# A change to a kernel

A Trainium2 kernel in raw Bass. Each change is traced through the code before it is run; then its result is given, and at the end why.

## The inputs

From the reference program:

~~~python
kernel_name = 'mk_adaln_attn_ffn_d2_seqx_r4_b45e8d'
~~~

The reference program's inputs, by name, type and shape:

~~~text
x: float32 [4, 512, 256]
cond_64: float32 [4, 64]
fside_16xSxS_0: float32 [16, 512, 512]
mask_BxS_bf1: bool [4, 512]
mask_BxS_bk0: bool [4, 512]
L0_cond_g_norm: float32 [256]
L0_cond_Wq: float32 [256, 1024]
L0_cond_Wkv: float32 [256, 128]
L0_cond_q_scale: float32 [64]
L0_cond_k_scale: float32 [64]
L0_cond_null_attn_bias: float32 [16]
L0_cond_w0: float32 [1, 256]
L0_cond_b0: float32 [256]
L0_cond_g0: float32 [256]
L0_cond_w1: float32 [256, 256]
L0_cond_b1: float32 [256]
L0_cond_g1: float32 [256]
L0_cond_w2: float32 [256, 16]
L0_cond_b2: float32 [16]
L0_cond_Wout: float32 [1024, 256]
L0_cond_g_out: float32 [256]
L0_attn_wq: float32 [256, 256]
L0_attn_wk: float32 [256, 256]
L0_attn_wv: float32 [256, 256]
L0_attn_wo: float32 [256, 256]
L0_cond2_wt: float32 [8, 256]
L0_cond2_wg: float32 [8, 64]
L0_cond2_w_gate: float32 [8, 256, 128]
L0_cond2_w_up: float32 [8, 256, 128]
L0_cond2_w_down: float32 [8, 128, 256]
L0_cond2_sw_gate: float32 [256, 256]
L0_cond2_sw_up: float32 [256, 256]
L0_cond2_sw_down: float32 [256, 256]
L0_ffn_w1_w: float32 [1024, 256]
L0_ffn_w1_s: float32 [1024]
L0_ffn_w2_w: float32 [1024, 256]
L0_ffn_w2_s: float32 [1024]
L0_ffn_h1_w: float32 [1024, 1024]
L0_ffn_h1_s: float32 [1024]
L0_ffn_h2_w: float32 [1024, 1024]
L0_ffn_h2_s: float32 [1024]
L0_ffn_w3_w: float32 [256, 1024]
L0_ffn_w3_s: float32 [256]
L1_cond_g_in: float32 [256]
L1_cond_null_attn_bias: float32 [16]
L1_cond_Wq: float32 [256, 1024]
L1_cond_Wkv: float32 [256, 128]
L1_cond_Wo: float32 [1024, 256]
L1_cond_g_out: float32 [256]
L1_attn_wq: float32 [256, 256]
L1_attn_bq: float32 [256]
L1_attn_wk: float32 [256, 256]
L1_attn_bk: float32 [256]
L1_attn_wv: float32 [256, 256]
L1_attn_bv: float32 [256]
L1_attn_wo: float32 [256, 256]
L1_attn_bo: float32 [256]
L1_cond2_wt: float32 [8, 256]
L1_cond2_wg: float32 [8, 64]
L1_cond2_w_gate: float32 [8, 256, 128]
L1_cond2_w_up: float32 [8, 256, 128]
L1_cond2_w_down: float32 [8, 128, 256]
L1_cond2_sw_gate: float32 [256, 256]
L1_cond2_sw_up: float32 [256, 256]
L1_cond2_sw_down: float32 [256, 256]
L1_ffn_attention_mask: float32 [4, 1, 1024, 1024]
L1_ffn_position_ids: int32 [4, 1024]
L1_ffn_router_w: float32 [256, 1]
L1_ffn_router_b: float32 [1]
L1_ffn_wq: float32 [256, 256]
L1_ffn_wk: float32 [256, 256]
L1_ffn_wv: float32 [256, 256]
L1_ffn_wo: float32 [256, 256]
L1_ffn_w1: float32 [256, 1024]
L1_ffn_w2: float32 [1024, 256]
L1_ffn_ln1: float32 [256]
L1_ffn_ln2: float32 [256]
~~~

## The kernel

This version passes the check below. Parts that the changes do not touch are left out, as marked.

~~~python
from contextlib import ExitStack
import numpy as np
import concourse.bass as bass
from concourse import mybir
ALU = mybir.AluOpType
ACT = mybir.ActivationFunctionType
AX = mybir.AxisListType
F32 = mybir.dt.float32
BF16 = mybir.dt.bfloat16
U8 = mybir.dt.uint8
F32R = mybir.dt.float32r
I32 = mybir.dt.int32
U32 = mybir.dt.uint32
P = 128
B = 4
S = 512
# ... lines 17 to 19 left out
H = 16
# ... lines 21 to 37 left out
        self.engine, self.sem, self.n = engine, sem, 0
# ... lines 39 to 71 left out
        ins = dve.bn_stats(st[:, t, :], src(t))
    link(ins)
    for t in range(tiles):
        ins = dve.bn_aggr(mv[:, t, :], st[:, t, :])
# ... lines 76 to 83 left out
def cond_tiles(nc, ctx, layer):
    sb = lambda n, s, d=F32: ctx.enter_context(nc.sbuf_tensor(f"ca{layer}_" + n, s, d))
# ... lines 86 to 97 left out
    w.update({
# ... lines 99 to 101 left out
        "sc": sb("sc", [P, 4]), "qr": sb("qr", [P, 2, DH]),
# ... lines 103 to 105 left out
def load_cond(sp, a, w, tmp, sm):
# ... lines 107 to 110 left out
    for half in range(2):
        part = slice(half * DH, half * DH + DH)
# ... lines 113 to 123 left out
    link = Chain(dve, sm["cw_chain"])
# ... lines 125 to 133 left out
def spread_null_value(engine, w):
    for half in range(2):
        part = slice(half * DH, half * DH + DH)
# ... lines 137 to 143 left out
def key_sums(dve, w, prod, c):
    for s in range(SETS):
        ins = dve.tensor_reduce(w["wn"][:, c, :].rearrange("p (j c) -> p j c", j=4)[:, :, 2 * s:2 * s + 2],
                                prod[:, 512 * s:512 * s + 512].rearrange("p (j e d) -> p j e d", j=4, d=DH), AX.X, ALU.add)
    return ins
def table_tiles(pr, pt, Q1):
    spare = [pt[:, :, :, :].rearrange("p e t k -> p (e t k)"), pr[:, :, :, :].rearrange("p a e k -> p (a e k)"),
# ... lines 151 to 159 left out
    r.update(w1=take(1, DC, D), w2=take(1, DC, H), tab=take(1, NPOS)[0:H], b2=take(1, 1)[0:H])
    r.update(st=take(1, NP, 6), mv=take(1, NP, 2), ve=take(1, NP), rstd=take(1, NP))
    r.update(xst=take(1, B * NT, 6), xve=take(1, B * NT), square=take(1, DH))
    r.update(prod0=take(2, INNER), prod1=take(2, INNER), selectors=take(2, MC, P))
# ... lines 164 to 171 left out
def cond_attention(nc, env, w, layer, later=None, gated=None):
    L0 = layer == 0
    X, PS, ident, a, hTs = env["X"], env["PS"], env["ident"], env["dram"], env["hTs"]
    U = MC * NT
    N = B * U
    with ExitStack() as ctx:
        sb = lambda n, s, d=F32: ctx.enter_context(nc.sbuf_tensor(f"cb{layer}_" + n, s, d))
        sm = Sems(ctx, nc, COND_SEMS + (TABLE_SEMS if L0 else ""))
# ... lines 180 to 192 left out
        pr, pt = sb("pr", [P, 2, 2, S]), sb("pt", [P, 2, NT, S])
        if L0:
            sc = sb("sc", [P, 3, 2, S])
# ... lines 196 to 201 left out
            r = table_tiles(pr, pt, QT[1])
# ... lines 203 to 215 left out
        def biases(v, e):
            b, u, m, t = at(v)
            return sc[:, v % 3, e, 0:width(t)] if L0 else bias[:, m % 2, e, packed(t):packed(t) + width(t)]
        def tensor_program(pe):
# ... lines 220 to 286 left out
            def scores(v):
# ... lines 288 to 295 left out
                for e in range(2):
                    part = slice(DH * e, DH * e + DH)
# ... lines 298 to 300 left out
            def turn(v):
                b, u, m, t = at(v)
                for e in range(2):
# ... lines 304 to 306 left out
                    for j in range(t + 1):
                        ins = pe.transpose(PS[:, bank, j * P:j * P + P], pr[:, v % 2, e, j * P:j * P + P], ident)
                    ins.then_inc(ring.filled(("p", v, e)), 1)
            def values(b, m):
# ... lines 311 to 315 left out
                for j in range(NT):
                    for e in range(2):
                        part = slice(DH * e, DH * e + DH)
# ... lines 319 to 493 left out
        def vector_program(dve):
            link = Chain(dve, sm["ca_chain"])
            def normalise_x(b):
                for t in range(NT):
                    i = b * NT + t
                    ins = dve.tensor_scalar(xn[:, t, :], X[:, i, :], mv[:, i, 0:1], rstd[:, i:i + 1], ALU.subtract, ALU.mult)
# ... lines 500 to 507 left out
            def keys_values(b):
# ... lines 509 to 514 left out
                if L0:
                    link(dve.tensor_tensor(k2[:, :, :], k, k, ALU.mult))
                    dve.tensor_reduce(ks[:, :], k2[:, :, :], AX.X, ALU.add).then_inc(sm["ca_ks"], 1)
# ... lines 518 to 592 left out
            def null_difference(b):
                dve.wait_ge(sm["ca_D"], U * (b + 1))
                dve.tensor_tensor(pn[:, :, :], nm[:, b % 2], sneg[:, b % 2], ALU.subtract).then_inc(sm["ca_pd"], 1)
# ... lines 596 to 611 left out
            def out_normalised(b):
                dve.wait_ge(sm["ca_ostd"], b + 1)
                link(dve.reciprocal(orstd[:, :], ove[:, :]))
                for t in range(NT):
                    ins = dve.tensor_scalar(ob[:, t, :], ob[:, t, :], omv[:, t, 0:1], orstd[:, t:t + 1], ALU.subtract,
# ... lines 617 to 623 left out
            def last_normalised(t):
                dve.wait_ge(sm["ca_ostd"], B + t)
                link(dve.reciprocal(orstd[:, t:t + 1], ove[:, t:t + 1]))
                dve.tensor_scalar(ob[:, t, :], ob[:, t, :], omv[:, t, 0:1], orstd[:, t:t + 1], ALU.subtract,
# ... lines 628 to 632 left out
            def block_sums(b, c):
                ring.wait_emptied(dve, ("h", b, c))
                dve.tensor_reduce(gated["sums"][:, c, b, :], hTs[:, b * DC + c, :].rearrange("p (n k) -> p n k", k=64), AX.X, ALU.add)
            def last_row_statistics():
                for t in range(NT):
                    ins = dve.bn_stats(st[:, t, :], X[:, (B - 1) * NT + t, :])
# ... lines 639 to 648 left out
            def hidden_rows(layer):
# ... lines 650 to 652 left out
                for t in range(NP):
                    dve.scalar_tensor_tensor(out=r["h"][:, t, :], in0=r["h"][:, t, :], scalar=r["mv"][:, t, 0:1],
                                             in1=r["g1" if layer else "g0"], op0=ALU.subtract,
# ... lines 656 to 666 left out
            def row_statistics(lo, hi, loaded):
                dve.wait_ge(sm[loaded], 16)
                for i in range(lo, hi):
                    ins = dve.bn_stats(r["xst"][:, i, :], X[:, i, :])
# ... lines 671 to 675 left out
            def null_key_square():
# ... lines 677 to 680 left out
                dve.tensor_reduce(w["sc"][:, 1:2], r["square"], AX.X, ALU.add).then_inc(sm["cw_sum"], 1)
            def null_key():
                dve.wait_ge(sm["cw_root"], 1)
                link(dve.tensor_scalar(w["sc"][:, 2:3], w["sc"][:, 2:3], 1e-12, None, ALU.max))
                link(dve.reciprocal(w["sc"][:, 3:4], w["sc"][:, 2:3]))
                link(dve.tensor_scalar(w["kn"][:, :], w["kn"][:, :], w["sc"][:, 3:4], None, ALU.mult))
# ... lines 687 to 822 left out
            if later:
                dve.wait_ge(env["loads"]["kw_in"], 12 * 16)
                dve.tensor_tensor(later["bkp"][:, :, :], later["bk"][:, :].unsqueeze(2).to_broadcast([P, CH, 2]),
                                  later["parity"][:, :].unsqueeze(1).to_broadcast([P, CH, 2]), ALU.mult)
# ... lines 827 to 879 left out
        def scalar_program(act):
# ... lines 881 to 898 left out
            def exponential(v):
# ... lines 900 to 904 left out
                for e in range(2):
                    k = place(2 * m + e)
                    ins = act.activation(pr[:, v % 2, e, 0:n], biases(v, e), ACT.Exp,
# ... lines 908 to 918 left out
            def null_exponential(b):
                act.wait_ge(sm["ca_pd"], b + 1)
                act.activation(pn[:, :, :], pn[:, :, :], ACT.Exp).then_inc(sm["ca_pn"], 1)
# ... lines 922 to 950 left out
            if L0:
# ... lines 952 to 957 left out
                act.activation(w["sc"][:, 2:3], w["sc"][:, 1:2], ACT.Sqrt).then_inc(sm["cw_root"], 1)
# ... lines 959 to 1023 left out
        def sync_program(sp):
# ... lines 1025 to 1031 left out
            if L0:
# ... lines 1033 to 1037 left out
                load("xs_first", X[:, 0:NT, :], a["x"][0].rearrange("(t p) d -> p t d", p=P))
# ... lines 1039 to 1057 left out
                load("xs_in", X[:, NT:, :], a["x"][1:].rearrange("b (t p) d -> p (b t) d", p=P))
# ... lines 1059 to 1088 left out
HC = 4
# ... lines 1090 to 1093 left out
    sb = lambda n, s, d=F32: ctx.enter_context(nc.sbuf_tensor("ga_" + n, s, d))
# ... lines 1095 to 1130 left out
def gated_attention(nc, env, w):
    X, PS, ident, hTs = env["X"], env["PS"], env["ident"], env["hTs"]
    UNITS = 2 * NT
    LAST = UNITS * GROUPS
    with ExitStack() as ctx:
        sb = lambda n, s, d=F32: ctx.enter_context(nc.sbuf_tensor("gb_" + n, s, d))
        sm = Sems(ctx, nc, GATED_SEMS)
# ... lines 1138 to 1154 left out
        rows = lambda g: slice(32 * g, 32 * g + 32)
        first_bank = lambda x: 2 * (x % 2) if x < UNITS else 0
        last_bank = lambda i: 0 if i % 2 else 2
        chunk = lambda n: slice(n % HC * P, n % HC * P + P)
        heads = lambda n: slice(n % HC * HC, n % HC * HC + HC)
        spread = lambda x: x.rearrange("p t (g o d) -> p t g o d", g=HC, o=2)
        staged = {"wq": w["q8"], "wk": w["k8"]}
        def tensor_program(pe):
            def means(name):
                bank = ring.put(pe, name)
                for ch in range(DC):
                    for c in range(DC):
                        ins = pe.matmul(PS[:, bank, ch * B * NB:(ch + 1) * B * NB], w[name][:, c, ch * P:ch * P + P],
                                        hm[:, c, :, :].rearrange("p b n -> p (b n)"), start=(c == 0), stop=(c == DC - 1))
                ins.then_inc(ring.filled(name), 1)
            def block_scores(b):
                bank = ring.put(pe, ("bs", b))
                pe.wait_ge(sm["gt_kd"], b + 1)
                for ch in range(DC):
                    ins = pe.matmul(PS[0:NB, bank, ch * 2 * P:ch * 2 * P + 2 * P], qm[:, ch, b, :], kd[:, ch, :], start=True,
# ... lines 1175 to 1390 left out
        def vector_program(dve):
# ... lines 1392 to 1409 left out
            def gates(b):
# ... lines 1411 to 1418 left out
                dve.tensor_reduce(gdiag[:, :], gd[:, :, :], AX.X, ALU.add).then_inc(sm["gt_gd"], 1)
# ... lines 1420 to 1432 left out
            def block_maxima(n, i):
# ... lines 1434 to 1436 left out
                dve.tensor_reduce(bmax[:, n % 2, t, g:g + 2, 0:NB],
                                  PS[:, bank:bank + 2, :].rearrange("p g (n k) -> p g n k", k=64), AX.X, ALU.max)\
                   .then_inc(sm["gt_M"], 1)
            def maxima(n):
# ... lines 1441 to 1445 left out
                dve.tensor_reduce(negated, bmax[:, n % 2], AX.X, ALU.max, negate=True).then_inc(sm["gt_nm"], 1)
# ... lines 1447 to 1465 left out
            def chosen_blocks(n):
                bank = ring.take(dve, ("aT", n))
                most = PS[:, bank, P:P + 2]
                link(dve.tensor_reduce(most, PS[:, bank, 0:P].rearrange("p (e k) -> p e k", k=64), AX.X, ALU.max))
                dve.scalar_tensor_tensor(out=sel[:, :, :], in0=most.unsqueeze(1).to_broadcast([P, NT * HC, 2]),
# ... lines 1471 to 1491 left out
            def project_out(b, k):
                bank = ring.take(dve, ("wo", b, k))
                x = X[:, b * NT + 2 * k:b * NT + 2 * k + 2, :]
# ... lines 1495 to 1533 left out
        def scalar_program(act):
# ... lines 1535 to 1548 left out
            def gate_rows(n):
                bank = ring.take(act, ("gate", n))
                if n == 0:
                    for g in range(HC):
                        part = slice(32 * g, 32 * g + AD)
# ... lines 1554 to 1557 left out
            def project_values(b, k):
# ... lines 1559 to 1563 left out
                for o in range(2):
                    part = slice(64 * o, 64 * o + 64)
                    ins = act.activation(Vb[part, b % 2, 2 * k:2 * k + 2, :, o, :], src[part], ACT.Copy)
                ins.then_inc(ring.emptied(("v", b, k)), 1)
            def shifted(n):
                act.wait_ge(sm["gt_a"], n + 1)
                act.activation(aa[:, n % 3], aa[:, n % 3], ACT.Exp).then_inc(sm["gt_ae"], 1)
            def probabilities(n, i):
# ... lines 1572 to 1577 left out
                act.activation(pt[:, n % 2, g:g + 2, t, :], PS[:, bank:bank + 2, :], ACT.Exp)\
# ... lines 1579 to 1712 left out
NE = 8
# ... lines 1714 to 1720 left out
    sb = lambda n, s, d=F32: ctx.enter_context(nc.sbuf_tensor(f"ex{layer}_" + n, s, d))
# ... lines 1722 to 1732 left out
def load_experts(sp, a, w, sm, layer):
    pre = f"L{layer}_cond2_"
    for es, sem in ((slice(0, 2), "ex_first"), (slice(2, NE), "ex_more")):
# ... lines 1736 to 1748 left out
    sb = lambda n, s, d=F32: ctx.enter_context(nc.sbuf_tensor("ff_" + n, s, d))
# ... lines 1750 to 1774 left out
def expert_layer(nc, env, layer, wr, sel, later=None, out=None):
    L0 = layer == 0
    X, PS, ident, a = env["X"], env["PS"], env["ident"], env["dram"]
    with ExitStack() as ctx:
        sb = lambda n, s, d=F32: ctx.enter_context(nc.sbuf_tensor(f"eb{layer}_" + n, s, d))
        sm = Sems(ctx, nc, EXPERT_SEMS + (FFN_SEMS if L0 else CHOICE_SEMS))
# ... lines 1781 to 1783 left out
        lg, sc, pri, s1, s2, sc2 = (sb(n, [P, NT, NE]) for n in ("lg", "sc", "pri", "s1", "s2", "sc2"))
        mx, su, m1, m2, pm = (sb(n, [P, NT]) for n in ("mx", "su", "m1", "m2", "pm"))
# ... lines 1786 to 1825 left out
        with nc.Block() as block:
            def tensor_program(pe):
                def turn_x(b, c):
                    bank = mixed.put(pe, ("x", b, c))
                    for t in range(NT):
                        ins = pe.transpose(PS[:, bank, t * P:t * P + P], X[:, b * NT + t, c * P:c * P + P], ident)
# ... lines 1832 to 2075 left out
                def token_scores(ring, q, pair):
                    groups = (2 * pair, 2 * pair + 1)
                    banks = [ring.put(pe, ("S", q, gg)) for gg in groups]
                    if pair == 0:
                        at(("qkT", q)).wait_emptied(pe, ("qkT", q))
                    for ch in range(HC):
                        for gg, bank in zip(groups, banks):
                            part = slice(32 * gg, 32 * gg + 32)
                            ins = pe.matmul(PS[0:R, bank, ch * R:ch * R + R], qkT[part, 0, ch, :], qkT[part, 1, ch, :],
                                            start=True, stop=True, tile_position=(32 * gg, 0))
                            if ch == HC - 1:
# ... lines 2087 to 2134 left out
                def back_to_rows(ring, q):
                    for half in range(2):
                        bank = ring.put(pe, ("sc", q, half))
# ... lines 2138 to 2144 left out
                        ins.then_inc(ring.filled(("sc", q, half)), 1)
# ... lines 2146 to 2271 left out
            def vector_program(dve):
# ... lines 2273 to 2285 left out
                def route_start(b):
# ... lines 2287 to 2291 left out
                    link(dve.tensor_reduce(mx[:, :], lg[:, :, :], AX.X, ALU.max))
                    dve.tensor_tensor(lg[:, :, :], lg[:, :, :], wide(mx), ALU.subtract).then_inc(sm["ex_ready"], 1)
                def pick(scores, top, chosen):
                    link(dve.tensor_reduce(top[:, :], scores[:, :, :], AX.X, ALU.max))
                    link(dve.tensor_tensor(pri[:, :, :], scores[:, :, :], wide(top), ALU.is_equal))
                    link(dve.tensor_tensor(pri[:, :, :], pri[:, :, :], first, ALU.mult))
                    link(dve.tensor_reduce(pm[:, :], pri[:, :, :], AX.X, ALU.max))
                    link(dve.tensor_tensor(chosen[:, :, :], pri[:, :, :], wide(pm), ALU.is_equal))
                def route_first(b):
                    dve.wait_ge(sm["ex_exp"], b + 1)
                    link(dve.tensor_reduce(su[:, :], lg[:, :, :], AX.X, ALU.add))
                    link(dve.reciprocal(su[:, :], su[:, :]))
                    link(dve.tensor_tensor(sc[:, :, :], lg[:, :, :], wide(su), ALU.mult))
                    pick(sc, m1, s1)
                def route_second(b):
                    link(dve.tensor_scalar(sc2[:, :, :], s1[:, :, :], -1.0, 1.0, ALU.mult, ALU.add))
                    link(dve.tensor_tensor(sc2[:, :, :], sc2[:, :, :], sc[:, :, :], ALU.mult))
                    link(dve.tensor_tensor(sc2[:, :, :], sc2[:, :, :], s1[:, :, :], ALU.subtract))
                    pick(sc2, m2, s2)
                def route_end(b):
# ... lines 2312 to 2315 left out
                    link(dve.tensor_tensor(s1[:, :, :], s1[:, :, :], sc[:, :, :], ALU.mult))
                    dve.tensor_tensor(comb[:, :, 0:NE], s1[:, :, :], wide(m1), ALU.mult)
                    dve.tensor_tensor(comb[:, :, 32:CR], s1[:, :, :], wide(m1), ALU.mult).then_inc(sm["ex_comb"], 1)
                def copy_weights(b):
# ... lines 2320 to 2322 left out
                    dve.tensor_tensor(cT[32:CR, :], PS[32:CR, bank, :], cT[32:CR, :].bitcast(F32),
                                      ALU.subtract).then_inc(mixed.emptied(("cT", b)), 1)
# ... lines 2325 to 2348 left out
                def halves(step, j):
                    part = slice(2 * j, 2 * j + 2)
                    return [[right(step, i, n)[:, part, :] for n in range(2)] for i in range(2)], part
                def first_sums(b, step, j):
# ... lines 2353 to 2359 left out
                    dve.tensor_tensor(T1(b)[:, part, :], B_[0][1], B_[0][0], ALU.subtract).then_inc(sm["st_T1"], 1)
                    dve.wait_ge(sm["st_T1"], 2 * (2 * b + step - 1) + j + 1)
                    dve.tensor_tensor(T2[:, part, :], B_[1][1], T1(b)[:, part, :], ALU.subtract).then_inc(sm["st_T2"], 1)
                def third_sum(b, step, j):
                    B_, part = halves(step, j)
                    dve.tensor_tensor(B_[0][1], B_[1][1], B_[0][1], ALU.subtract).then_inc(sm["st_T3"], 1)
                def fourth_sum(b, step, j):
# ... lines 2367 to 2371 left out
                    dve.tensor_tensor(T4[:, part, :], B_[1][0], T2[:, part, :], ALU.subtract).then_inc(sm["st_T4"], 1)
# ... lines 2373 to 2437 left out
                def add_out(b, i):
# ... lines 2439 to 2448 left out
                    xv = X[:, b * NT + 2 * half:b * NT + 2 * half + 2, :]
                    dve.tensor_tensor(xv, xv, ot[:, :, :], ALU.add).then_inc(sm["ff_x"], 1)
                def row_statistics(b):
                    for t in range(NT):
                        ins = dve.bn_stats(later["st"][:, t, :], X[:, b * NT + t, :])
# ... lines 2454 to 2464 left out
                def own_weights():
                    choose(dve.tensor_tensor(own[:, :, :], wb[:, :].rearrange("p (t k) -> p t k", k=P),
                                             ident.unsqueeze(1).to_broadcast([P, NT, P]), ALU.mult))
                    choose(dve.tensor_reduce(wc[:, :], own[:, :, :], AX.X, ALU.add))
# ... lines 2469 to 2485 left out
                def angles():
# ... lines 2487 to 2493 left out
                    tok(dve.tensor_scalar(n[:, :, :], n[:, :, :], MAGIC, None, ALU.subtract))
# ... lines 2495 to 2527 left out
                def rope(q):
# ... lines 2529 to 2541 left out
                    dve.tensor_tensor(qp[:, :, 0:HD], ta[:, 0], tb[:, 0], ALU.subtract)
                    dve.tensor_tensor(qp[:, :, HD:AD], ta[:, 1], tb[:, 1], ALU.add).then_inc(sm["rb_rope"], 1)
                def token_scores(q):
# ... lines 2545 to 2554 left out
                    tok(dve.tensor_reduce(mxs[:, :], sT[:, :, :], AX.X, ALU.max))
                    dve.tensor_tensor(sT[:, :, :], sT[:, :, :], mxs[:, :].unsqueeze(2).to_broadcast([R, H, R]),
                                      ALU.subtract).then_inc(sm["rb_sub"], 1)
# ... lines 2558 to 2577 left out
                def kept_rows(q):
                    for t in range(q * NT, q * NT + NT):
                        ins = dve.scalar_tensor_tensor(out=Y[:, t, 0:D], in0=Y[:, t, 0:D], scalar=rest[:, t:t + 1],
                                                       in1=X[:, t, :], op0=ALU.mult, op1=ALU.add)
                    tok(ins)
                def back_to_rows(q):
                    for half in range(2):
                        item = ("sc", q, half)
# ... lines 2586 to 2602 left out
                for b in range(B if L0 else 0):
# ... lines 2604 to 2636 left out
                    if not more:
# ... lines 2638 to 2640 left out
                        done = slice(0, (B - 1) * NT)
# ... lines 2642 to 2733 left out
            def scalar_program(act):
# ... lines 2735 to 2737 left out
                def exponential(b):
                    act.wait_ge(sm["ex_ready"], b + 1)
                    act.activation(lg[:, :, :], lg[:, :, :], ACT.Exp).then_inc(sm["ex_exp"], 1)
# ... lines 2741 to 2811 left out
                def token_exponential(q):
                    act.wait_ge(sm["rb_sub"], q + 1)
                    act.activation(sT[:, :, :], sT[:, :, :], ACT.Exp).then_inc(sm["rb_exp"], 1)
# ... lines 2815 to 2910 left out
            def pool_program(pool):
                for step in (1, 2):
                    pool.wait_ge(sm[f"ff_h{step}in"], 16)
                    h = wf[f"h{step}"]
                    pool.tensor_tensor(h[:, 0:KH, S:2 * S], h[:, 0:KH, 0:S], h[:, 0:KH, S:2 * S],
                                       ALU.subtract).then_inc(sm["st_S3"], 1)
                pool.wait_ge(sm["st_S3"], 2)
                pool.wait_ge(sm["ex_rowof"], 1)
                for n in range(4 * B):
# ... lines 2920 to 2923 left out
                    pool.tensor_tensor(S2[:, :, :], left(step, x, 1, 1), left(step, x, 1, 0), ALU.subtract).then_inc(sm["st_S"], 1)
# ... lines 2925 to 2930 left out
                    pool.tensor_tensor(S4, left(step, x, 0, 1), S2[:, :, :], ALU.subtract).then_inc(sm["st_S"], 1)
# ... lines 2932 to 2941 left out
            def sync_program(sp):
# ... lines 2943 to 2947 left out
                    load_cond(sp, a, later, tmp, sm)
                else:
                    routed_loads(sp, a, wr)
                    sp.dma_start(numbers[:, :], a["c_mask_rows"]).then_inc(sm["rc_numbers"], 16)
                    for b in range(B):
                        sp.dma_start(pi[:, b, :], a["L1_ffn_position_ids"][b * P:b * P + P, :]).then_inc(sm["rc_pos"], 16)
                    o4 = out.rearrange("b (t p) d -> b p t d", p=P)
                    for b in range(B):
                        for half in range(2):
                            at(("sc", b, half)).wait_emptied(sp, ("sc", b, half))
                            t0 = 2 * half
                            sp.dma_start(o4[b][:, t0:t0 + 2, :], Y[:, b * NT + t0:b * NT + t0 + 2, 0:D])\
                              .then_inc(sm["rb_store"], 16)
                    sp.wait_ge(sm["rb_store"], 16 * 2 * B)
            block.tensor(tensor_program)
            block.vector(vector_program)
            block.scalar(scalar_program)
            block.gpsimd(pool_program if L0 else rows_of_mask)
            block.sync(sync_program)
        nc.all_engine_barrier(sems_to_clear=sm.all)
CH = 2
HR = 8
def chunked_tiles(nc, ctx):
    sb = lambda n, s, d=F32: ctx.enter_context(nc.sbuf_tensor("cc_" + n, s, d))
    w = {"wq": sb("wq", [P, DC, D]), "wk": sb("wk", [P, DC, D]), "wv": sb("wv", [P, DC, D]),
         "wo": sb("wo", [P, DC, D]), "bq": sb("bq", [P, CH]), "bk": sb("bk", [P, CH]), "bv": sb("bv", [P, D]),
         "bo": sb("bo", [P, D]), "parity": sb("parity", [P, 2]), "group": sb("group", [P, HR]),
         "head_rows": sb("head_rows", [H * NT, D]), "later": sb("later", [P, NT, NT]),
         "bkp": sb("bkp", [P, CH, 2]), "bvh": sb("bvh", [H * NT, D])}
    return w
def load_chunked(sp, a, w, sm):
    for n in ("wq", "wk", "wv", "wo"):
        sp.dma_start(w[n][:, :, :], a["L1_attn_" + n].rearrange("(c p) n -> p c n", p=P)).then_inc(sm["kw_in"], 16)
    for n in ("bv", "bo"):
        sp.dma_start(w[n][:, :], a["L1_attn_" + n].unsqueeze(0).to_broadcast([P, D])).then_inc(sm["kw_in"], 16)
    for n in ("bq", "bk"):
        sp.dma_start(w[n][:, :], a["L1_attn_" + n]).then_inc(sm["kw_in"], 16)
    for n in ("parity", "group", "head_rows"):
        sp.dma_start(w[n][:, :], a["c_" + n]).then_inc(sm["kw_in"], 16)
    sp.dma_start(w["later"][:, :, :], a["c_later"]).then_inc(sm["kw_in"], 16)
CHUNKED_SEMS = ("cc_chain cc_S cc_sub cc_exp cc_zero cc_ones cc_hm cc_hr cc_kb cc_xbo cc_isub cc_iexp cc_ai cc_vm "
                "cc_t_full0 cc_t_full1 cc_t_free0 cc_t_free1 cc_m_full0 cc_m_full1 cc_m_free0 cc_m_free1")
def chunked_attention(nc, env, w):
    X, PS, ident, hTs = env["X"], env["PS"], env["ident"], env["hTs"]
    N = B * NT
    VW = 32
    with ExitStack() as ctx:
        sb = lambda n, s, d=F32: ctx.enter_context(nc.sbuf_tensor("cd_" + n, s, d))
        sm = Sems(ctx, nc, CHUNKED_SEMS)
        q, k = sb("q", [P, 2, CH, S]), sb("k", [P, 2, CH, 2, S])
        V = sb("V", [P, 2, NT, H, VW])
        hm, hr = sb("hm", [P, B, DC, NT]), sb("hr", [P, B, DC, H, NT])
        kmb, kb = sb("kmb", [P, CH, B, NT]), sb("kb", [P, CH * B, HR, NT])
# ... lines 3001 to 3007 stand in the diff
        turned = Ring(sm, "cc_t", (4, 5))
        mixed = Ring(sm, "cc_m", (6, 7))
        bt = lambda s: divmod(s, NT)
        with nc.Block() as block:
            @block.tensor
            def _(pe):
                def project(name, b, ch):
                    bank = mixed.put(pe, (name, b, ch))
                    for c in range(DC):
                        ins = pe.matmul(PS[:, bank, :], w["w" + name][:, c, ch * P:ch * P + P], hTs[:, b * DC + c, :],
                                        start=(c == 0), stop=(c == DC - 1))
                    ins.then_inc(mixed.filled((name, b, ch)), 1)
                def project_values(b, half):
                    bank = mixed.put(pe, ("v", b, half))
                    for e in range(2):
                        t = 2 * half + e
                        for c in range(DC):
                            ins = pe.matmul(PS[:, bank, e * D:e * D + D], hTs[:, b * DC + c, t * P:t * P + P],
                                            w["wv"][:, c, :], start=(c == 0), stop=(c == DC - 1))
                    ins.then_inc(mixed.filled(("v", b, half)), 1)
                def mean_keys():
                    bank = mixed.put(pe, "km")
                    pe.wait_ge(sm["cc_hm"], 1)
                    for ch in range(CH):
                        for c in range(DC):
                            ins = pe.matmul(PS[:, bank, ch * N:ch * N + N], w["wk"][:, c, ch * P:ch * P + P], hm[:, :, c, :],
                                            start=(c == 0), stop=(c == DC - 1))
                    ins.then_inc(mixed.filled("km"), 1)
                def mean_values(b):
                    bank = mixed.put(pe, ("vm", b))
                    if b == 0:
                        pe.wait_ge(sm["cc_hr"], 1)
                    for c in range(DC):
                        ins = pe.matmul(PS[0:H * NT, bank, 0:D], hr[:, b, c].rearrange("p h j -> p (h j)"), w["wv"][:, c, :],
                                        start=(c == 0), stop=(c == DC - 1))
                    ins.then_inc(mixed.filled(("vm", b)), 1)
                def chunk_scores(b):
                    bank = mixed.put(pe, ("si", b))
                    if b == 0:
                        pe.wait_ge(sm["cc_kb"], 1)
                    mixed.wait_emptied(pe, ("q", b, 1))
                    for t in range(NT):
                        for ch in range(CH):
                            o = t * H * NT + ch * HR * NT
                            ins = pe.matmul(PS[:, bank, o:o + HR * NT], q[:, b % 2, ch, t * P:t * P + P],
                                            kb[:, ch * B + b].rearrange("p r j -> p (r j)"), start=True, stop=True)
                    ins.then_inc(mixed.filled(("si", b)), 1)
                def turn_chunk_weights(b):
                    bank = mixed.put(pe, ("aiT", b))
                    pe.wait_ge(sm["cc_ai"], b + 1)
                    for t in range(NT):
                        ins = pe.transpose(PS[0:H * NT, bank, t * P:t * P + P], ai[:, t].rearrange("p h j -> p (h j)"), ident)
                    ins.then_inc(mixed.filled(("aiT", b)), 1)
                def scores(s):
                    b, t = bt(s)
# ... lines 3063 to 3081 stand in the diff
                def values(s):
                    b, t = bt(s)
                    bank = turned.put(pe, ("A", s))
                    if t == 0:
                        mixed.wait_emptied(pe, ("v", b, 1))
                        if b == 0:
                            pe.wait_ge(sm["cc_ones"], 2)
                    for i in range(HC):
                        turned.wait_emptied(pe, ("p", s, i))
                        for g in range(HC):
                            ins = pe.matmul(PS[32 * g:32 * g + 32, bank, i * P:i * P + P], V[:, b % 2, t, HC * i + g, :],
                                            pt[:, i, g * P:g * P + P], start=True, stop=True, tile_position=(0, 32 * g))
                    ins.then_inc(turned.filled(("A", s)), 1)
                def finish(s):
                    b, t = bt(s)
                    bank = mixed.put(pe, ("R", s))
                    turned.wait_emptied(pe, ("A", s))
                    for i in range(HC):
                        ins = pe.transpose(PS[:, bank, i * P:i * P + P], A[:, s % 2, i * P:i * P + P], ident)
                    ins.then_inc(mixed.filled(("R", s)), 1)
                    bank = mixed.put(pe, ("I", s))
                    mixed.wait_emptied(pe, ("aiT", b))
                    pe.wait_ge(sm["cc_vm"], b + 1)
                    pe.matmul(PS[:, bank, 0:D], aiT[:, b % 2, t * P:t * P + P], vm[:, b % 2, :], start=True,
                              stop=True).then_inc(mixed.filled(("I", s)), 1)
                def turn_out(b, c):
                    bank = mixed.put(pe, ("OT", b, c))
                    mixed.wait_emptied(pe, ("I", b * NT + NT - 1))
                    for t in range(NT):
                        ins = pe.transpose(PS[:, bank, t * P:t * P + P], O[:, b % 2, t, c * P:c * P + P], ident)
                    ins.then_inc(mixed.filled(("OT", b, c)), 1)
                def project_out(b, half):
                    bank = mixed.put(pe, ("out", b, half))
                    mixed.wait_emptied(pe, ("OT", b, 0))
                    mixed.wait_emptied(pe, ("OT", b, 1))
                    for e in range(2):
                        t = 2 * half + e
                        for c in range(DC):
                            ins = pe.matmul(PS[:, bank, e * D:e * D + D], OT[:, c, t * P:t * P + P], w["wo"][:, c, :],
                                            start=(c == 0), stop=(c == DC - 1))
                    ins.then_inc(mixed.filled(("out", b, half)), 1)
                project("q", 0, 0)
                project("q", 0, 1)
                project("k", 0, 0)
                project("k", 0, 1)
                mean_keys()
                scores(0)
                chunk_scores(0)
                project_values(0, 0)
                project_values(0, 1)
                for s in range(N):
                    b, t = bt(s)
                    more = b + 1 < B
                    if s + 1 < N:
                        scores(s + 1)
                    if s:
                        finish(s - 1)
                    turn(s, 0)
                    turn(s, 1)
                    if t == 0:
                        turn_chunk_weights(b)
                    elif more and t < 3:
                        project("k", b + 1, t - 1)
                    turn(s, 2)
                    turn(s, 3)
                    if t == 0:
                        mean_values(b)
                        if more:
                            project("q", b + 1, 0)
                    elif t == 1 and b:
                        turn_out(b - 1, 0)
                    elif t == 2 and b:
                        project_out(b - 1, 0)
                    elif t == 3 and more:
                        project_values(b + 1, 0)
                    values(s)
                    if t == 0 and more:
                        project("q", b + 1, 1)
                    elif t == 1 and b:
                        turn_out(b - 1, 1)
                    elif t == 2:
                        if b:
                            project_out(b - 1, 1)
                        if more:
                            chunk_scores(b + 1)
                    elif t == 3 and more:
                        project_values(b + 1, 1)
                finish(N - 1)
                for c in range(DC):
                    turn_out(B - 1, c)
                for half in range(2):
                    project_out(B - 1, half)
# ... lines 3174 to 3180 stand in the diff
                                      ALU.mult).then_inc(mixed.emptied(("q", b, ch)), 1)
                def project_values(b, half):
                    bank = mixed.take(dve, ("v", b, half))
                    if b < 2 and half == 0:
                        dve.wait_ge(sm["cc_ones"], b + 1)
                    dve.tensor_tensor(V[:, b % 2, 2 * half:2 * half + 2, :, 0:AD],
                                      PS[:, bank, :].rearrange("p (t h d) -> p t h d", t=2, d=AD),
                                      w["bv"][:, :].rearrange("p (h d) -> p h d", d=AD).unsqueeze(1)
                                      .to_broadcast([P, 2, H, AD]), ALU.add).then_inc(mixed.emptied(("v", b, half)), 1)
                def mean_keys():
                    bank = mixed.take(dve, "km")
                    for ch in range(CH):
                        ins = dve.tensor_scalar(kmb[:, ch].rearrange("p b j -> p (b j)"), PS[:, bank, ch * N:ch * N + N],
                                                w["bk"][:, ch:ch + 1], None, ALU.add)
                    ins.then_inc(mixed.emptied("km"), 1)
                    mixed.wait_emptied(dve, "km")
                    dve.tensor_tensor(kb[:, :, :, :],
                                      kmb[:, :, :, :].rearrange("p c b j -> p (c b) j").unsqueeze(2)
                                      .to_broadcast([P, CH * B, HR, NT]),
                                      w["group"][:, :].unsqueeze(1).unsqueeze(3).to_broadcast([P, CH * B, HR, NT]),
                                      ALU.mult).then_inc(sm["cc_kb"], 1)
                def chunk_scores(b):
                    bank = mixed.take(dve, ("si", b))
                    dve.tensor_tensor(si[:, :, :, :], PS[:, bank, 0:NT * H * NT].rearrange("p (t h j) -> p t h j", t=NT, j=NT),
                                      w["later"][:, :, :].unsqueeze(2).to_broadcast([P, NT, H, NT]),
                                      ALU.add).then_inc(mixed.emptied(("si", b)), 1)
                    mixed.wait_emptied(dve, ("si", b))
                    link(dve.tensor_reduce(mi[:, :, :], si[:, :, :, :], AX.X, ALU.max))
                    dve.tensor_tensor(si[:, :, :, :], si[:, :, :, :], mi[:, :, :].unsqueeze(3).to_broadcast([P, NT, H, NT]),
                                      ALU.subtract).then_inc(sm["cc_isub"], 1)
                def chunk_weights(b):
                    dve.wait_ge(sm["cc_iexp"], b + 1)
                    link(dve.tensor_reduce(ri[:, :, :], si[:, :, :, :], AX.X, ALU.add))
                    link(dve.reciprocal(ri[:, :, :], ri[:, :, :]))
                    if b:
                        mixed.wait_emptied(dve, ("aiT", b - 1))
                    dve.tensor_tensor(ai[:, :, :, :], si[:, :, :, :], ri[:, :, :].unsqueeze(3).to_broadcast([P, NT, H, NT]),
                                      ALU.mult).then_inc(sm["cc_ai"], 1)
                def mean_values(b):
                    bank = mixed.take(dve, ("vm", b))
                    dve.tensor_tensor(vm[:, b % 2, :], PS[0:H * NT, bank, 0:D], w["head_rows"][:, :],
                                      ALU.mult).then_inc(mixed.emptied(("vm", b)), 1)
# ... lines 3223 to 3234 stand in the diff
                    inside = PS[:, bank, :].rearrange("p (h d) -> p h d", d=VW)
                    ot = O[:, b % 2, t, :].rearrange("p (h d) -> p h d", d=AD)
                    link(dve.reciprocal(rden[:, :], inside[:, :, AD]))
                    dve.tensor_tensor(ot, inside[:, :, 0:AD], rden[:, :].unsqueeze(2).to_broadcast([P, H, AD]),
                                      ALU.mult).then_inc(mixed.emptied(("R", s)), 1)
                    mixed.wait_emptied(dve, ("R", s))
                    bank = mixed.take(dve, ("I", s))
                    dve.tensor_tensor(O[:, b % 2, t, :], O[:, b % 2, t, :], PS[:, bank, 0:D],
                                      ALU.add).then_inc(mixed.emptied(("I", s)), 1)
                def turn_out(b, c):
                    bank = mixed.take(dve, ("OT", b, c))
                    dve.tensor_copy(OT[:, c, :], PS[:, bank, :]).then_inc(mixed.emptied(("OT", b, c)), 1)
                def project_out(b, half):
                    bank = mixed.take(dve, ("out", b, half))
                    if half == 0:
                        dve.wait_ge(sm["cc_xbo"], b + 1)
                    xv = X[:, b * NT + 2 * half:b * NT + 2 * half + 2, :]
                    dve.tensor_tensor(xv, xv, PS[:, bank, :].rearrange("p (t d) -> p t d", d=D),
                                      ALU.add).then_inc(mixed.emptied(("out", b, half)), 1)
                link(dve.tensor_reduce(hm[:, :, :, :].rearrange("p b c j -> p (b c) j"),
                                       hTs[:, :, :].rearrange("p a (j k) -> p a j k", k=P), AX.X, ALU.add))
                dve.tensor_scalar(hm[:, :, :, :], hm[:, :, :, :], 1 / P, None, ALU.mult).then_inc(sm["cc_hm"], 1)
                queries(0, 0)
                queries(0, 1)
                mean_keys()
                shifted(0)
                chunk_scores(0)
                project_values(0, 0)
                project_values(0, 1)
                chunk_weights(0)
                for s in range(N):
                    b, t = bt(s)
                    more = b + 1 < B
                    if s:
                        finish(s - 1)
                    if s + 1 < N:
                        shifted(s + 1)
                    if t == 0:
                        mean_values(b)
                        if more:
                            queries(b + 1, 0)
                            queries(b + 1, 1)
                    elif t == 1 and b:
                        turn_out(b - 1, 0)
                        turn_out(b - 1, 1)
                    elif t == 2:
                        if b:
                            project_out(b - 1, 0)
                            project_out(b - 1, 1)
                        if more:
                            chunk_scores(b + 1)
                    elif t == 3 and more:
                        project_values(b + 1, 0)
                        project_values(b + 1, 1)
                        chunk_weights(b + 1)
                finish(N - 1)
                turn_out(B - 1, 0)
                turn_out(B - 1, 1)
                project_out(B - 1, 0)
                project_out(B - 1, 1)
            @block.gpsimd
            def _(pool):
                for n in range(2):
                    pool.memset(V[:, n], 0.0).then_inc(sm["cc_zero"], 1)
                for n in range(2):
                    pool.wait_ge(sm["cc_zero"], n + 1)
                    pool.memset(V[:, n, :, :, AD], 1.0).then_inc(sm["cc_ones"], 1)
                pool.wait_ge(sm["cc_hm"], 1)
                pool.tensor_copy(hr[:, :, :, :, :].rearrange("p b c h j -> p (b c) h j"),
                                 hm[:, :, :, :].rearrange("p b c j -> p (b c) j").unsqueeze(2)
                                 .to_broadcast([P, B * DC, H, NT])).then_inc(sm["cc_hr"], 1)
                for b in range(B):
                    xv = X[:, b * NT:b * NT + NT, :]
                    pool.tensor_tensor(xv, xv, w["bo"][:, :].unsqueeze(1).to_broadcast([P, NT, D]),
                                       ALU.add).then_inc(sm["cc_xbo"], 1)
            @block.scalar
            def _(act):
                def keys(b, ch):
                    bank = mixed.take(act, ("k", b, ch))
                    for e in range(2):
                        ins = act.activation(k[:, b % 2, ch, e, :], PS[:, bank, :], ACT.Identity,
                                             bias=w["bkp"][:, ch, e:e + 1], scale=w["parity"][:, e:e + 1])
                    ins.then_inc(mixed.emptied(("k", b, ch)), 1)
                def chunk_exponential(b):
# ... lines 3319 to 3326 stand in the diff
                def values(s):
                    bank = turned.take(act, ("A", s))
                    act.activation(A[:, s % 2, :], PS[:, bank, :], ACT.Copy).then_inc(turned.emptied(("A", s)), 1)
                keys(0, 0)
                keys(0, 1)
                exponential(0)
                chunk_exponential(0)
                for s in range(N):
                    b, t = bt(s)
                    more = b + 1 < B
                    turn(s, 0)
                    turn(s, 1)
                    if t == 0:
                        bank = mixed.take(act, ("aiT", b))
                        act.activation(aiT[:, b % 2, :], PS[0:H * NT, bank, :], ACT.Copy)\
                           .then_inc(mixed.emptied(("aiT", b)), 1)
                    elif more and t < 3:
                        keys(b + 1, t - 1)
                    turn(s, 2)
                    turn(s, 3)
                    values(s)
                    if s + 1 < N:
                        exponential(s + 1)
                    if t == 2 and more:
                        chunk_exponential(b + 1)
        nc.all_engine_barrier(sems_to_clear=sm.all)
def routed_weights(nc, env, ctx):
    sb = lambda n, s, d=F32: ctx.enter_context(nc.sbuf_tensor("rw_" + n, s, d))
    w = {n: sb(n, [P, DC, D]) for n in ("wq", "wk", "wv", "wo")}
    w.update(w1=sb("w1", [P, DC, DF]), w2=sb("w2", [P, FC, D]), ln1=sb("ln1", [P, DC]), ln2=sb("ln2", [P, DC]),
             router=sb("router", [P, DC]), router_b=sb("router_b", [P, 1]), ones=sb("ones", [P, S]),
             before=sb("before", [P, NT, S]), ranks=sb("ranks", [P, KSEL]), inv=sb("inv", [P, HD]),
             last=sb("last", [KSEL, P]))
    w["loaded"] = env["loads"]
    return w
def routed_loads(sp, a, w):
    sm = w["loaded"]
    def load(dst, src):
        sp.dma_start(dst, src).then_inc(sm["rw_in"], 16)
    load(w["router"][:, :], a["L1_ffn_router_w"])
    load(w["router_b"][:, :], a["L1_ffn_router_b"].unsqueeze(0).to_broadcast([P, 1]))
    load(w["ones"][:, :], a["c_ones"])
    load(w["before"][:, :, :], a["c_before"])
    load(w["ranks"][:, :], a["c_ranks"])
    load(w["last"][:, :], a["c_last"])
    load(w["inv"][:, :], a["c_inv"])
    load(w["ln1"][:, :], a["L1_ffn_ln1"])
    load(w["ln2"][:, :], a["L1_ffn_ln2"])
    for n in ("wq", "wk", "wv", "wo", "w1", "w2"):
        load(w[n][:, :, :], a["L1_ffn_" + n].rearrange("(c p) n -> p c n", p=P))
TWO_PI = 2 * np.pi
TP_HIGH = 6.28125
# ... lines 3379 to 3381 left out
def program(nc, a, out):
    with ExitStack() as ctx:
        sb = lambda n, s, d=F32: ctx.enter_context(nc.sbuf_tensor(n, s, d))
        env = {"dram": a, "loads": Sems(ctx, nc, "rw_in kw_in gw_in ex_small")}
        env["PS"] = ctx.enter_context(nc.psum_tensor("PS", [P, 8, 512], F32))
        env["X"] = sb("X", [P, B * NT, D])
        env["rel"] = nc.dram_tensor("rel_table", [H, NPOS], F32).ap()
        cI, cCm = sb("ident", [P, P]), sb("causal", [P, P])
        env.update(ident=cI[:, :], head_of=sb("head_of", [P, SETS, 32]), causal=cCm[:, :])
# ... lines 3391 to 3393 left out
        with ExitStack() as hctx:
            env["hTs"] = hctx.enter_context(nc.sbuf_tensor("hTs", [P, B * DC, S], F32))
# ... lines 3396 to 3400 left out
        with ExitStack() as hctx:
            w = cond_tiles(nc, hctx, 1)
            expert_layer(nc, env, 0, None, None, w)
            env["hTs"] = hctx.enter_context(nc.sbuf_tensor("hTs1", [P, B * DC, S], F32))
# ... lines 3405 to 3418 left out
    half, col, s, m = p // DH, np.arange(32), np.arange(SETS), np.arange(MC)
# ... lines 3420 to 3464 left out
def kernel(**inputs):
# ... lines 3466 to 3480 left out
    for name in ("L1_attn_wq", "L1_attn_wk", "L1_attn_bq", "L1_attn_bk"):
        v = host[name].reshape(-1, CH, 2, HC, AD).transpose(0, 1, 3, 2, 4).reshape(-1, D)
        host[name] = v if v.shape[0] > 1 else v.reshape(CH, P).T
# ... lines 3484 to 3495 left out
~~~

## The check

Each version is built for the chip and then run in the instruction-level simulator with its race detector on. The run must end, and the outputs must be finite and agree with the reference within bounds. A version can fail by a data race, a semaphore race, a deadlock, NaN or inf, wrong values, a read of memory that it has not written, or a refusal by the build. The simulator fills memory that was never written with NaN and refuses most reads of bytes that still belong to an earlier tile. The race detector takes semaphore waits and drains, with what follows from them, as order. Queue order serves between TensorE's matmuls and transposes, except in the row-tile case below; on another engine it does not order a compute instruction's write after an earlier compute instruction's read, whatever the distance. It also counts as data races, when nothing orders them, two engines on one PSUM bank and 32-partition quadrant, reads included; two matmuls from different row tiles of one tiling mode into one bank and quadrant; and two Pool instructions in which different Q7 cores both read or both write the same 16 partitions, the cores being counted from each operand's start partition. A wait on an engine's compute instruction covers its earlier compute instructions. Most reads of SBUF or PSUM bytes last written under another tensor's name are refused, padding included.

## Change 1, to the kernel above

~~~diff
--- before.py
+++ after.py
@@ -3001,7 +3001,7 @@
         si, ai = sb("si", [P, NT, H, NT]), sb("ai", [P, NT, H, NT])
         mi, ri = sb("mi", [P, NT, H]), sb("ri", [P, NT, H])
         aiT, vm = sb("aiT", [H * NT, 2, S]), sb("vm", [H * NT, 2, D])
-        mx = sb("mx", [P, H])
+        mx = sb("mx", [P, CH, HC, 2])
         sc, pr, pt = sb("sc", [P, 2, HC, 4 * P]), sb("pr", [P, 2, HC, 4 * P]), sb("pt", [P, 4, S])
         A = sb("A", [P, 2, S])
         rden, O, OT = sb("rden", [P, H]), sb("O", [P, 2, NT, D]), sb("OT", [P, DC, S])
@@ -3063,19 +3063,19 @@
                     if t == 0:
                         mixed.wait_emptied(pe, ("q", b, 1))
                         mixed.wait_emptied(pe, ("k", b, 1))
-                    if s:
-                        pe.wait_ge(sm["cc_sub"], s)
                     for ch in range(CH):
+                        if s:
+                            pe.wait_ge(sm["cc_sub"], CH * (s - 1) + ch + 1)
                         for g in range(HC):
                             part = slice(32 * g, 32 * g + 32)
                             ins = pe.matmul(PS[:, g, ch * 2 * P:ch * 2 * P + 2 * P], q[part, b % 2, ch, t * P:t * P + P],
                                             k[part, b % 2, ch, :, t * P:t * P + P], start=True, stop=True,
                                             tile_position=(32 * g, 0))
-                    ins.then_inc(sm["cc_S"], 1)
+                        ins.then_inc(sm["cc_S"], 1)
                 def turn(s, i):
                     bank = turned.put(pe, ("p", s, i))
-                    if i == 0:
-                        pe.wait_ge(sm["cc_exp"], s + 1)
+                    if i % 2 == 0:
+                        pe.wait_ge(sm["cc_exp"], CH * s + i // 2 + 1)
                     for g in range(HC):
                         ins = pe.transpose(PS[:, bank, g * P:g * P + P], pr[:, s % 2, g, i * P:i * P + P], ident)
                     ins.then_inc(turned.filled(("p", s, i)), 1)
@@ -3174,7 +3174,7 @@
             @block.vector
             def _(dve):
                 link = Chain(dve, sm["cc_chain"])
-                s4 = PS[:, 0:HC, :].rearrange("p g (i k) -> p (g i) k", k=P)
+                pair = lambda x, ch: x[:, :, ch * 2 * P:ch * 2 * P + 2 * P].rearrange("p g (i k) -> p g i k", k=P)
                 def queries(b, ch):
                     bank = mixed.take(dve, ("q", b, ch))
                     dve.tensor_scalar(q[:, b % 2, ch, :], PS[:, bank, :], w["bq"][:, ch:ch + 1], 0.25, ALU.add,
@@ -3223,12 +3223,14 @@
                     mixed.wait_emptied(dve, ("vm", b))
                     dve.tensor_tensor(vm[:, b % 2, :], vm[:, b % 2, :], w["bvh"][:, :], ALU.add).then_inc(sm["cc_vm"], 1)
                 def shifted(s):
-                    dve.wait_ge(sm["cc_S"], s + 1)
-                    link(dve.tensor_reduce(mx[:, :], s4, AX.X, ALU.max))
-                    if s >= 2:
-                        dve.wait_ge(sm["cc_exp"], s - 1)
-                    dve.tensor_tensor(sc[:, s % 2].rearrange("p g (i k) -> p (g i) k", k=P), s4,
-                                      mx[:, :].unsqueeze(2).to_broadcast([P, H, P]), ALU.subtract).then_inc(sm["cc_sub"], 1)
+                    for ch in range(CH):
+                        dve.wait_ge(sm["cc_S"], CH * s + ch + 1)
+                        link(dve.tensor_reduce(mx[:, ch], pair(PS[:, 0:HC, :], ch), AX.X, ALU.max))
+                        if s >= 2:
+                            dve.wait_ge(sm["cc_exp"], CH * (s - 2) + ch + 1)
+                        dve.tensor_tensor(pair(sc[:, s % 2], ch), pair(PS[:, 0:HC, :], ch),
+                                          mx[:, ch].unsqueeze(3).to_broadcast([P, HC, 2, P]),
+                                          ALU.subtract).then_inc(sm["cc_sub"], 1)
                 def finish(s):
                     b, t = bt(s)
                     bank = mixed.take(dve, ("R", s))
@@ -3319,8 +3321,10 @@
                     act.wait_ge(sm["cc_isub"], b + 1)
                     act.activation(si[:, :, :, :], si[:, :, :, :], ACT.Exp).then_inc(sm["cc_iexp"], 1)
                 def exponential(s):
-                    act.wait_ge(sm["cc_sub"], s + 1)
-                    act.activation(pr[:, s % 2], sc[:, s % 2], ACT.Exp).then_inc(sm["cc_exp"], 1)
+                    for ch in range(CH):
+                        act.wait_ge(sm["cc_sub"], CH * s + ch + 1)
+                        half = slice(ch * 2 * P, ch * 2 * P + 2 * P)
+                        act.activation(pr[:, s % 2, :, half], sc[:, s % 2, :, half], ACT.Exp).then_inc(sm["cc_exp"], 1)
                 def turn(s, i):
                     bank = turned.take(act, ("p", s, i))
                     act.activation(pt[:, i, :], PS[:, bank, :], ACT.Copy).then_inc(turned.emptied(("p", s, i)), 1)
~~~

### Trace

1. The hunks in order.
 - `mx` changes from `[P, H]` to `[P, CH, HC, 2]`, both 16 floats per partition (CH = 2, HC = 4).
 - PE `scores`: the `cc_sub` wait moves inside the `ch` loop with count `CH * (s - 1) + ch + 1`; the `cc_S` increment moves inside it too, so there are two per step. PSUM banks 0 to 3, columns `ch*256` to `ch*256+255`.
 - PE `turn`: the `cc_exp` wait is now at i = 0 and i = 2, count `CH * s + i // 2 + 1`.
 - DVE: `s4` is replaced by `pair`, a view of one 256-column half of four rows.
 - DVE `shifted`: two rounds of wait, reduce, subtract, touching banks 0 to 3, `mx`, `sc`, `cc_S`, `cc_exp`, `cc_sub`.
 - ACT `exponential`: two rounds over halves of `sc` and `pr`, with `cc_sub` and `cc_exp`.

2. `mx`. `mx[:, ch]` is `[P, 4, 2]`, and `tensor_reduce(mx[:, ch], pair(PS[:, 0:HC, :], ch), AX.X, ALU.max)` takes `[P, 4, 2, 128]` down to that shape. Each half has its own eight floats, written by the linked reduce before the subtract reads them. The size is unchanged, so space does not move. A rewrite at step s+1 waits for `cc_S`, whose matmuls wait for the `cc_sub` of the earlier subtract of the same ch; that orders the new write after the old read. Closed by `pe.wait_ge(sm["cc_sub"], CH * (s - 1) + ch + 1)`.

3. Shapes and legality. `pair(sc[:, s % 2], ch)` is `[P, 4, 2, 128]`, as is the PSUM operand, and the broadcast `mx[:, ch].unsqueeze(3)` goes to `[P, HC, 2, P]`. Three free dimensions also occur in `V[:, b % 2, 2 * half:2 * half + 2, :, 0:AD]`. The subtract has one PSUM tensor input, within the limit that the Trainium skill's PSUM page sets for VectorE, and `sc` and `pr` are fp32 in SBUF. ACT reads and writes `[P, 4, 256]`. `half` there is a local slice in `exponential`. Nothing is refused on the printed lines.

4. Semaphore counts.
 - s = 0: PE raises `cc_S` to 1 after ch 0 and 2 after ch 1. DVE waits for 1, then 2, raising `cc_sub` to 1, then 2. ACT waits for 1, then 2, raising `cc_exp` to 1, then 2. `turn(0, 0)` waits for 1; `turn(0, 2)` waits for 2.
 - s = 2: PE waits `cc_sub` >= 3 and 4, the two subtracts of step 1. DVE waits `cc_S` >= 5 and 6 and `cc_exp` >= 1 and 2, the two halves of step 0 that free `sc[:, 0]`.
 - s = 15 (N = 16): PE waits 29 and 30; DVE waits 31 and 32; `turn(15, 2)` waits `cc_exp` >= 32, the total.
 Each semaphore has one incrementing engine, in a consistent order. The counts agree.

5. Data layout between halves. ch 0 fills columns 0:256, which are i = 0 and 1 in `pr[:, s % 2, g, i * P:i * P + P]`; ch 1 fills i = 2 and 3. `i // 2` therefore selects the half needed. For reuse of `pr`, ACT at step s comes after it took all four `turned` items ("p", s-2, i) of step s-2, whose transposes read the old `pr`; `turned.take` orders this. Values are right if accesses are ordered.

6. Is there a deadlock? `scores(s + 1)` is issued before `turn(s, 0)`, and its second wait is `cc_sub` >= 2s+2. DVE `shifted(s)` needs only both `cc_S` of step s, already issued, and `cc_exp` of step s-2. ACT reached `exponential(s - 2)` well before. At s = 1, `scores(2)` waits for 3 and 4, both made by `shifted(1)`, issued in trip 0 of the DVE loop. No cycle is seen.

7. PSUM at s = 0. The ch 0 round ends with `ins.then_inc(sm["cc_S"], 1)` on g = 3, and a wait on it covers the earlier TensorE matmuls, since MATMULs complete in program order. PE then enters ch = 1; `if s:` is false, so no wait stands before
 `pe.matmul(PS[:, g, ch * 2 * P:ch * 2 * P + 2 * P], ...)`
 which writes columns 256:512 of banks 0 to 3, all 128 partitions. Meanwhile DVE passes `dve.wait_ge(sm["cc_S"], CH * s + ch + 1)` at count 1 and runs the reduce over columns 0:256 of banks 0 to 3, all partitions.
 Is there an order between them? The reduce follows ch 0 only. The ch 1 matmuls follow ch 0 on PE and wait for nothing from DVE. None exists.

8. Do disjoint columns save it? One bank is 2 KiB per partition, 512 fp32 values, so both halves lie in the same bank. The Trainium skill's PSUM page states that TensorE writing and VectorE reading one bank and 32-partition quadrant at once collide even at disjoint columns, and says to guard by bank and quadrant, not address. The check counts that pair as a data race. The suspicion stands: bank 0, quadrant 0 already has it, PE ch 1, g = 0 against the DVE reduce of ch 0.
 The before version raised `cc_S` once, after both ch rounds, so no matmul of that step remained when DVE read.

9. Steady state. At s = 3, PE ch 0 waits for `cc_sub` >= 5, the ch 0 subtract of step 2. It may then write columns 0:256 of banks 0 to 3 while DVE runs the reduce or subtract of step 2, ch 1, on columns 256:512 of the same banks. Before, one `cc_sub` covered the whole read. The same recurs at later steps, s = 15 among them, so the pair occurs in both directions.

10. Row tiles among the matmuls. `tile_position=(32 * g, 0)` with bank g gives each row tile its own bank, and both ch rounds of one g use the same tile. No conflict between TensorE writes. `start=True` in ch 1 clears bits, not data, and nothing accumulates onto ch 0, so values are unaffected.

11. Weighing. Shapes, counts, layout and progress close. The PSUM overlap of step 7 has no ordering line on any schedule and is met at the very first step of the loop; that of step 9 follows it. The forecast is a data race on PSUM banks 0 to 3, first between the ch 1 score matmuls and the DVE reduce of ch 0.

Verdict before the run: it fails with a data race (chance of passing: 3 in 100).

### Result

The version failed with a data race.

~~~text
PsumBankConflict: PSUM bank conflict (core 0): DVE READ(PS) and the earlier PE WRITE(PS) both use PSUM bank 0, partitions 0-31, and nothing orders them: the earlier instruction is PE instruction #6180 and engine DVE is only synchronized with PE instructions through #6179.
Prior Instruction I-20204 :  PE Matmult out=[dt.float32@PS_set+256:[[4096, 128], [1, 256]]] in=[dt.float32@cd_k_set+1024:[[4096, 32], [512, 2], [1, 128]], dt.float32@cd_q_set+512:[[2048, 32], [1, 128]]] start_tensor_calc=True stop_tensor_calc=True tile_size=(32, 128) tile_position=(0, 0) 
Current Instruction I-21488 : DVE TensorReduce wait:S[cc_S]>=1 out=[dt.float32@cd_mx_set:[[16, 128], [1, 8]]] in=[dt.float32@PS_set:[[4096, 128], [512, 4], [128, 2], [1, 128]]] op=AluOpType.max axis=AxisListType.X  update:S[cc_chain]++1
~~~

## Trying a fix

Step 7 found it, and step 9 its mirror. `PS_set+256` at tile position (0, 0) is the ch 1, g = 0 matmul, #6180; `S[cc_S]>=1` covers only #6179. Both directions need whole-step waits: a ch 1 wait on the same step's subtract would deadlock against `finish(s - 1)`.

~~~diff
--- before.py
+++ after.py
@@ -3066,5 +3066,5 @@
                     for ch in range(CH):
                         if s:
-                            pe.wait_ge(sm["cc_sub"], CH * (s - 1) + ch + 1)
+                            pe.wait_ge(sm["cc_sub"], CH * s)
                         for g in range(HC):
                             part = slice(32 * g, 32 * g + 32)
@@ -3225,5 +3225,5 @@
                 def shifted(s):
                     for ch in range(CH):
-                        dve.wait_ge(sm["cc_S"], CH * s + ch + 1)
+                        dve.wait_ge(sm["cc_S"], CH * s + CH)
                         link(dve.tensor_reduce(mx[:, ch], pair(PS[:, 0:HC, :], ch), AX.X, ALU.max))
                         if s >= 2:
~~~

DVE now reads banks 0 to 3 only after both score rounds of its step, and PE writes them again only after both subtracts of the step before. The split of subtract, exponential and transposes into halves stays. `CH * s` and `CH * s + CH` are reached with the same issue order as the passing kernel, so no cycle appears. The remaining risk is a hidden fault between the interleaved halves of `sc` or `pr`, whose columns are disjoint; it weighs little. Chance of passing: 91 in 100.

The patched version passed the check.

The pass confirms that the two waits order these accesses in the simulator; the patched version was not run on a chip. The patch cures the fault in both directions, though no run tested either wait alone. The deadlock that the try names was not run either, and it rests on `mixed.take`, whose body is left out. It gives up the overlap of score matmuls with the DVE reads; halves of subtract, exponential and transposes stay. "covers only #6179" is too narrow: the message has DVE synchronized "through #6179", earlier instructions included.

## Why change 1 failed

The deciding rule, in the check and on the Trainium skill's PSUM page, is that two engines are kept apart by bank and 32-partition quadrant, not by columns. Before the change, one `cc_S` and one `cc_sub` per step covered whole banks. A run on a chip would be harmed when the accesses overlap: the page reports `PSUM_COLLISION`, status 1004 and wrong data in colliding reads, disjoint columns included.

The trace in hindsight. The forecast was right, and steps 7 and 8 decided it, down to bank 0, quadrant 0. Step 9's overlap also stands: a ch 0 matmul of step s can meet the ch 1 reads of step s-1, as at s = 3 and s = 15. At s = 1, ch 1 waits `cc_sub` >= 2, which covers nothing of step 1, so step 7's overlap recurs there as well. Step 5 rested partly on `turned.take`, whose body is left out. The failing run settles step 7; it did not reach step 9's overlap, and the patched version has neither.

To carry over. When a semaphore is split so that one engine starts on part of a PSUM bank, check whether another engine may still read or write any columns of that bank and quadrant; disjoint columns give no protection.
